# A change to a kernel

A Trainium2 kernel in raw Bass. Each change is traced through the code before it is run; then its result is given, and at the end why.

## The inputs

From the reference program:

~~~python
kernel_name = 'mk_gnn_preln_d1_gnn_r8_a946c1'
~~~

The reference program's inputs, by name, type and shape:

~~~text
x: float32 [12500, 256]
src: int32 [212500]
dst: int32 [212500]
L0_gnn_g0: float32 [256]
L0_gnn_b0: float32 [256]
L0_gnn_W1a: float32 [256, 256]
L0_gnn_b1a: float32 [256]
L0_gnn_g1: float32 [256]
L0_gnn_bt1: float32 [256]
L0_gnn_W1b: float32 [256, 256]
L0_gnn_b1b: float32 [256]
L0_gnn_W2a: float32 [256, 256]
L0_gnn_b2a: float32 [256]
L0_gnn_g2: float32 [256]
L0_gnn_bt2: float32 [256]
L0_gnn_W2b: float32 [256, 256]
L0_gnn_b2b: float32 [256]
~~~

## The kernel

This version passes the check below. Parts that the changes do not touch are left out, as marked.

~~~python
import math
from contextlib import ExitStack
import concourse.bass as bass
from concourse import mybir
P = 128
N = 12500
D = 256
E = 212500
KC = D // P
LN_EPS = 1e-5
BN_EPS = 1e-5
NB = (N + P - 1) // P
NPAD = NB * P
LAST = N - (NB - 1) * P
CH = 7
NCH = NB // CH
LB = NCH // 2
NPAIR = NB // 2
PB = 4
G = 8
GE = G * P
NG = (E + GE - 1) // GE
TAIL = E - (NG - 1) * GE
R = 4
RW = 272
DP = 260
NALL = NG * NB
NC_G = (NG + P - 1) // P
FAR = 1.0e6
PLAIN = 24
FIRST = PLAIN * GE
STEP = 64
STRIDE = GE + STEP
REACH = 95
WIN = STRIDE + 2 * REACH
SHIFTS = 8
NGR = 197
NODES_PER_GROUP = GE * N / E
FIRST_NODE = FIRST * N / E
NODE_TOL = 32
BASE_MAX = float(N - 100)
LEAST = [max(STEP * (g - PLAIN) + FIRST_NODE - NODE_TOL - REACH, g * NODES_PER_GROUP - P) for g in range(NGR)]
MOST = [LEAST[g] + 2 * NODE_TOL + 2 ** SHIFTS for g in range(NGR)]
BLOCK_END = [max(g for g in range(NGR) if LEAST[g] < P * (b + 1)) for b in range(NB)]
BLOCKS_AFTER = [[b for b in range(NB) if BLOCK_END[b] == g] for g in range(NGR)]
BLOCKS_REACHED = [min(NB, int(MOST[g] // P) + 2) for g in range(NGR)]
SLOT = [g % R if g < NGR else R - 2 + (g - NGR) % 2 for g in range(NG)]
SLOT_BEFORE = [max([h for h in range(g) if SLOT[h] == SLOT[g]], default=None) for g in range(NG)]
QUADS = NGR // R
PREP_GROUPS = [(max(PLAIN, c * P), min(NGR, (c + 1) * P)) for c in range(NC_G)]
PREP_STAGES = SHIFTS + 8
PREP_AT = [{i + 2: i for i in range(PREP_STAGES)}, {2 * i + 40: i for i in range(PREP_STAGES)}]
assert NB % (2 * CH) == 0 and TAIL < GE and NG < NC_G * P
assert E - N + FIRST_NODE + NODE_TOL <= NGR * GE and STEP + 2 * REACH < 2 ** SHIFTS
assert len(BLOCKS_AFTER[NGR - 1]) == 2 and max(len(x) for x in BLOCKS_AFTER[:NGR - 1]) == 1
assert max(PREP_AT[0]) < PLAIN - R and max(PREP_AT[1]) < P - R
F32 = mybir.dt.float32
I32 = mybir.dt.int32
ALU = mybir.AluOpType
ACT = mybir.ActivationFunctionType
def build(nc, x, src, dst, g0, b0, W1a, b1a, g1, bt1, W1b, b1b, W2a, b2a, g2, bt2, W2b, b2b, out):
    tables = [nc.dram_tensor(f"node_rows_{i}", (NPAD, D), F32, kind="Internal").ap() for i in range(2)]
    layers = [(W1a, b1a, g1, bt1, W1b, b1b), (W2a, b2a, g2, bt2, W2b, b2b)]
    ctx = ExitStack()
    with ctx:
        def sb(name, shape, dt=F32):
            return ctx.enter_context(nc.sbuf_tensor(name, shape, dt))
        def pb(name, shape):
            return ctx.enter_context(nc.psum_tensor(name, shape, F32))
        def sem(name):
            return ctx.enter_context(nc.semaphore(name))
        acc = sb("acc", [P, (NB + 1) * DP])
        rows = sb("rows", [P, R * G * RW])
        def ring_rows(i, width):
            at = i * NC_G * (GE + 1)
            return rows[:, at:at + NC_G * width].rearrange("p (c e) -> p c e", e=width)
        dst_full = ring_rows(0, GE + 1)
        dst_given = dst_full[:, :, 0:GE]
        node_steps, src_rows, src_above = [ring_rows(i, GE) for i in range(1, 4)]
        edge_ints = sb("edge_ints", [P, NC_G * GE], I32)
# ... lines 81 to 85 left out
        work = sb("work", [P, 2 * NC_G * GE])
        dst_rows = work[:, 0:NC_G * GE].rearrange("p (c e) -> p c e", e=GE)
        edge_tmp = work[:, NC_G * GE:2 * NC_G * GE].rearrange("p (c e) -> p c e", e=GE)
        feat_major = work[:, 4 * D:(4 + CH) * D].rearrange("p (u k f) -> p u k f", k=KC, f=P)
        pre_relu = work[:, (4 + CH) * D:(6 + CH) * D].rearrange("p (u f) -> p u f", f=D)
        WIN_DST, WIN_TMP = 6 * D, 6 * D + WIN + 1
        work_ints = work[:, :].bitcast(I32)
        sp_rows = work[:, 0:2 * DP].rearrange("p (u w) -> p u w", w=DP)
        sp_src = edge_ints[:, NG * G:NG * G + NC_G * P].rearrange("p (c e) -> p c e", e=P)
        win_dst = work_ints[:, WIN_DST:WIN_DST + WIN + 1]
        win_tmp = work_ints[:, WIN_TMP:WIN_TMP + WIN]
        win_src = window_ints[:, 0:WIN]
        group_dst = work[:, WIN_DST:WIN_DST + GE]
        group_tmp = work[:, WIN_TMP:WIN_TMP + GE]
        group_src = window_ints[:, :].bitcast(F32)[:, 0:GE]
# ... lines 101 to 136 left out
        ln_mv = sb("ln_mv", [P, LB, CH, 2])
        ln_var = sb("ln_var", [P, LB, CH])
        ln_root = sb("ln_root", [P, LB, CH])
        ln_half = sb("ln_half", [P, CH])
        ln_scale = sb("ln_scale", [P, LB, CH])
        ln_bias = sb("ln_bias", [P, LB, CH])
        bn_stats = sb("bn_stats", [P, KC, NB * 6])
        bn_mv = sb("bn_mv", [P, KC, 2])
        bn_rstd = sb("bn_rstd", [P, KC])
        bn_scale = sb("bn_scale", [P, KC])
        bn_shift = sb("bn_shift", [P, KC])
        bn_var = sb("bn_var", [P, KC])
        bn_root = sb("bn_root", [P, KC])
# ... lines 150 to 172 left out
        bn_rooted = sem("bn_rooted")
        ln_ready = sem("ln_ready")
        h_ready = sem("h_ready")
        table_stored = sem("table_stored")
        src_transposed = sem("src_transposed")
        src_ready = sem("src_ready")
        sp_landed = sem("sp_landed")
        rest_marked = sem("rest_marked")
        src_plain = sem("src_plain")
        windows_loaded = sem("windows_loaded")
        windows_free = sem("windows_free")
        prep_step = sem("prep_step")
        prep_ready = sem("prep_ready")
# ... lines 186 to 197 left out
        sum_transposed = sem("sum_transposed")
        sum_taken = sem("sum_taken")
        z_done = sem("z_done")
        z_kept = sem("z_kept")
        z_measured = sem("z_measured")
        bn_step = sem("bn_step")
        bn_inverted = sem("bn_inverted")
        bn_fold = sem("bn_fold")
        act_ready = sem("act_ready")
        y_done = sem("y_done")
        y_biased = sem("y_biased")
        y_out = sem("y_out")
        x_again = [sem(f"x_again{i}") for i in range(2)]
        out_stored = sem("out_stored")
        def block_of(b):
            return acc[:, bass.ds(b * DP, D)]
        def half_block(b, k):
            return acc[:, bass.ds(b * DP + k * P, P)]
        def chunk_of(c):
            return acc[:, c * (CH * DP):(c + 1) * (CH * DP)].rearrange("p (k f) -> p k f", f=DP)[:, :, 0:D]
        def dram_chunk(dram, c):
            return dram[c * (CH * P):(c + 1) * (CH * P), :].rearrange("(k p) f -> p k f", p=P)
        def short_chunk(dram, sbuf):
            first = (NCH - 1) * CH * P
            cut = first + (CH - 1) * P
            return ((dram[first:cut, :].rearrange("(k p) f -> p k f", p=P), sbuf[:, 0:CH - 1, :]),
                    (dram[cut:N, :], sbuf[0:LAST, CH - 1, :]))
        def x_slot(i):
            return rows[:, i * CH * D:(i + 1) * CH * D].rearrange("p (k f) -> p k f", f=D)
        def at(table, i):
            return table[0:1, bass.ds(i, 1)]
        def tile_of(slot, t, width):
            return rows[:, (slot * G + t) * RW:(slot * G + t) * RW + width]
        EDGE_PIECES = ((0, P), (P, 64), (P + 64, NG - 1 - P - 64), (NG - 1, 1))
        EDGE_DMAS = 2 * len(EDGE_PIECES) + 1 + 4
        LOW, REST, FULL = FIRST - REACH, P - PLAIN, NGR - 1 - P
        WINDOW_DMAS = (4, 4)
        CONST_DMAS = 6 + 8
        BN = 4
        POOL_LOADED = 4
        POOL_SETUP = 7
        SETUP_CHECKED = 19
        SETUP_LANES = SETUP_CHECKED + 3 + NC_G
        SETUP_FOLDED = SETUP_LANES + 5 + NC_G + 2
        PREP_ROUNDS = 5
        def landed(layer, g):
            before = layer * SLOT.count(SLOT[g]) + SLOT[0:g].count(SLOT[g])
            return (before + 1) * 16
        def edge_rows(of, at, step, n, width):
            return bass.AP(of.tensor, of.offset + at, [[step, n], [1, width]])
        block = ctx.enter_context(nc.Block())
        @block.sync
        def _(sp):
            for c in range(LB):
                sp.dma_start(chunk_of(c), dram_chunk(x, c)).then_inc(x_loaded[c], 16)
            sp.wait_ge(pool_consts, 1)
            for of, to, width in ((dst, dst_int, GE + 1), (src, src_int, GE)):
# ... lines 255 to 258 left out
            for c in range(LB - 1):
                sp.wait_ge(x_loaded[c], 16)
                sp.dma_start(chunk_of(LB + c), dram_chunk(x, LB + c)).then_inc(x_loaded[c], 16)
            sp.wait_ge(x_loaded[LB - 1], 16)
            for dram, sbuf in short_chunk(x, chunk_of(NCH - 1)):
                sp.dma_start(sbuf, dram).then_inc(x_loaded[LB - 1], 16)
            def store_rows(t, c, done, count):
                sp.wait_ge(done, count)
                sp.dma_start(dram_chunk(tables[t], c), chunk_of(c)).then_inc(table_stored, 16)
            for c in range(NCH):
                store_rows(0, c, h_ready, c + 1)
            for i, (wa, _, _, _, wb, bb) in enumerate(layers):
                sp.dma_start(w_a[i][:, :, :], wa.rearrange("(k p) f -> p k f", p=P)).then_inc(consts_loaded, 16)
                sp.dma_start(w_b[i][:, :, :], wb.rearrange("(k p) f -> p k f", p=P)).then_inc(consts_loaded, 16)
                sp.dma_start(bias_b[i][:, :], bb.partition_broadcast(P)).then_inc(consts_loaded, 16)
            for i, v in enumerate((g0, b0, b1a, g1, bt1, b2a, g2, bt2)):
# ... lines 275 to 277 left out
            for of, to, width in ((dst, win_dst, WIN + 1), (src, win_src, WIN)):
                sp.dma_start(to[0:PLAIN, 0:width], edge_rows(of, 0, STRIDE, PLAIN, width)).then_inc(windows_loaded, 16)
                sp.dma_start(to[PLAIN:P, 0:width], edge_rows(of, LOW, STRIDE, REST, width)).then_inc(windows_loaded, 16)
            sp.wait_ge(windows_free, 1)
            for of, to, width in ((dst, win_dst, WIN + 1), (src, win_src, WIN)):
                at_row = LOW + REST * STRIDE
                sp.dma_start(to[0:FULL, 0:width], edge_rows(of, at_row, STRIDE, FULL, width)).then_inc(windows_loaded, 16)
                at_row += FULL * STRIDE
                sp.dma_start(to[FULL:FULL + 1, 0:E - at_row], edge_rows(of, at_row, STRIDE, 1, E - at_row)
                             ).then_inc(windows_loaded, 16)
            sp.wait_ge(src_plain, 1)
            sp.wait_ge(table_stored, 16 * NCH)
            _, found = nc.values_load_multi_w_load_instructions(sp_src[40:41, 0, 0:32], engines=(mybir.EngineType.SP,), min_val=0, max_val=N - 1)
            for i, v in enumerate(found):
                sp.dma_start(sp_rows[i:i + 1, 0, 0:D], tables[0][bass.ds(v, 1), :]).then_inc(sp_landed, 16)
            sp.wait_ge(sp_landed, 16 * 32)
            for c in range(NCH):
                store_rows(1, c, y_out, (c + 1) * CH)
            sp.wait_ge(groups_done, NG + NGR)
            def load_again(c):
                sp.dma_start(x_slot(c % 2), dram_chunk(x, c)).then_inc(x_again[c % 2], 16)
            load_again(0)
            load_again(1)
            for c in range(NCH):
                sp.wait_ge(y_out, NB + (c + 1) * CH)
                if c < NCH - 1:
                    sp.dma_start(dram_chunk(out, c), chunk_of(c)).then_inc(out_stored, 16)
                if c < NCH - 3:
                    load_again(c + 2)
                if c == NCH - 3:
                    for dram, sbuf in short_chunk(x, x_slot(1)):
                        sp.dma_start(sbuf, dram).then_inc(x_again[1], 16)
            for dram, sbuf in short_chunk(out, chunk_of(NCH - 1)):
                sp.dma_start(dram, sbuf).then_inc(out_stored, 16)
            sp.wait_ge(out_stored, 16 * (NCH + 1))
        @block.gpsimd
        def _(pool):
            pool.memset(dst_int[:, NC_G - 1, :], N)
            pool.memset(src_int[:, NC_G - 1, :], 0)
            pool.memset(window_ends[:, :, :], N)
            pool.memset(block_of(NB), 0.0)
# ... lines 319 to 324 left out
            pool.memset(ones[:, :], 1.0)
            pool.memset(acc[:, :].rearrange("p (b f) -> p b f", f=DP)[:, :, D:D + 1], 1.0).then_inc(pool_consts, 1)
            done = 0
            def setup(ins):
                nonlocal done
                ins.then_inc(pool_setup, 1)
                done += 1
# ... lines 332 to 338 left out
            pool.wait_ge(pool_setup, done)
            setup(pool.tensor_tensor(node_steps, dst_given, dst_full[:, :, 1:GE + 1], ALU.subtract))
            setup(pool.tensor_tensor(src_above, src_rows, dst_given, ALU.subtract))
            pool.wait_ge(pool_setup, done)
            setup(pool.tensor_tensor(dst_rows, node_steps, node_steps, ALU.mult))
            assert done == POOL_SETUP
            pool.tensor_copy(sp_src, src_rows[:, :, (G - 1) * P:G * P])
            pool.wait_ge(setup_done, SETUP_FOLDED - 2)
            pool.wait_ge(src_ready, 1)
            pool.memset(rows[:, :].rearrange("p (t w) -> p t w", w=RW)[:, :, D:D + 1], 1.0).then_inc(pool_consts, 1)
            pool.wait_ge(pool_consts, 3)
            def gather(layer):
                pool.wait_ge(table_stored, 16 * NCH * (layer + 1))
                for g in range(NG):
                    slot, before = SLOT[g], SLOT_BEFORE[g]
                    if layer == 0 and g in (PLAIN, P):
                        pool.wait_ge(src_plain, 1 if g == PLAIN else 2)
                    if layer == 0 and g == NGR:
                        pool.wait_ge(rest_marked, 1)
                    if before is not None:
                        pool.wait_ge(groups_done, layer * NG + before + 1)
                    for j in range(G):
                        if before is not None and before >= NGR:
                            pool.wait_ge(tile_landed[slot][j], landed(layer, before))
                        elif before is None and layer and slot >= R - 2:
                            pool.wait_ge(tile_landed[slot][j], landed(0, max(h for h in range(NG) if SLOT[h] == slot)))
                        limits = dict(bounds_check=NPAD - 1, oob_is_err=False) if g >= NGR else {}
                        pool.indirect_dma_start(
                            tile_of(slot, j, D), None, tables[layer][:, :],
                            bass.IndirectOffsetOnAxis(src_all[:, g * G + j:g * G + j + 1], 0), **limits
                        ).then_inc(tile_landed[slot][j], 16)
            gather(0)
            gather(1)
            for slot in range(R - 2, R):
                for j in range(G):
                    pool.wait_ge(tile_landed[slot][j], landed(1, max(h for h in range(NG) if SLOT[h] == slot)))
        @block.tensor
        def _(pe):
            pe.sem_inc(y_done, CH)
            pe.sem_inc(sum_transposed, 2)
            pe.wait_ge(pool_setup, POOL_LOADED)
            def tiles_to_columns(rows_of):
                for c in range(NC_G):
                    for j in range(G):
                        bank = pair_ps[c * (G // 4) + j // 4]
                        mm = pe.transpose(bank[:, (j % 4) * P:(j % 4 + 1) * P], rows_of[:, c, j * P:(j + 1) * P], ident[:, :])
                return mm
            tiles_to_columns(src_rows).then_inc(src_transposed, 1)
            pe.wait_ge(setup_done, SETUP_CHECKED)
            pe.matmul(agg_ps[1][:, 0:8], ones[:, :], checks[:, :], start=True, stop=True).then_inc(setup_products, 1)
# ... lines 389 to 400 left out
            def transpose_pair(q):
                pe.wait_ge(h_ready, (2 * q + 1) // CH + 1)
                if q >= PB:
                    pe.wait_ge(pair_measured, q - PB + 1)
                for u in range(2):
                    for k in range(KC):
                        at_col = (k * 2 + u) * P
                        mm = pe.transpose(pair_ps[q % PB][:, at_col:at_col + P], half_block(2 * q + u, k), ident[:, :])
                mm.then_inc(transposed, 1)
            def shift_product():
                pe.wait_ge(bn_step, BN)
                for k in range(KC):
                    mm = pe.matmul(set_ps[0:1, 0:D], bn_shift[:, k:k + 1], w_a[0][:, k, :], start=(k == 0), stop=(k == KC - 1))
                mm.then_inc(setup_products, 1)
            def walk(layer):
                width = D + 1 if layer == 0 else D
                def sum_group(g):
                    pe.wait_ge(onehot_ready, layer * NGR + g + 1)
                    for t in range(G):
                        pe.wait_ge(tile_landed[g % R][t], landed(layer, g))
                        mm = pe.matmul(agg_ps[g % 2][:, 0:width], onehot[:, g % 2, t, :], tile_of(g % R, t, width),
                                       start=(t == 0), stop=(t == G - 1))
                    mm.then_inc(groups_done, 1)
                def prep_product(c, i):
                    pe.wait_ge(prep_ready, c * (PREP_ROUNDS + 1) + i + 1)
                    if i == 0:
                        pe.matmul(set_ps[:, 0:P], ones[:, :], diag[:, 0, c, :], start=True, stop=False, skip_group_check=True)
                        mm = pe.matmul(set_ps[0:1, P:2 * P], first_block[:, c:c + 1], ident[:, :], start=False, stop=True,
                                       skip_group_check=True)
                    else:
                        of = group_dst if i < 3 else group_src
                        for j in range(4):
                            first = ((i - 1) % 2 * 4 + j) * P
                            mm = pe.transpose(set_ps[:, j * P:(j + 1) * P], of[:, first:first + P], ident[:, :])
                    mm.then_inc(prep_products, 1)
                def transpose_sum(b, par):
                    pe.wait_ge(sum_taken, b + (layer * NB + 1))
                    for k in range(KC):
                        mm = pe.transpose(tr_ps[par][:, k * P:(k + 1) * P], half_block(b, k), ident[:, :])
                    if layer == 0:
                        mm = pe.matmul(tr_ps[par][0:1, D:D + P], acc[:, b * DP + D:b * DP + D + 1], ident[:, :],
                                       start=True, stop=True)
                    mm.then_inc(sum_transposed, 1)
                def first_product(b, par):
                    pe.wait_ge(sum_taken, b + (layer * NB + 3))
                    pe.wait_ge(z_kept, b + (layer * NB + 1))
                    if layer == 0:
                        pe.wait_ge(setup_done, SETUP_FOLDED + 1)
                    for o in range(KC):
                        to, last = mm_ps[par][:, o * P:(o + 1) * P], o == KC - 1
                        for k in range(KC):
                            mm = pe.matmul(to, w_a[layer][:, k, o * P:(o + 1) * P], feat_major[:, par, k, :],
                                           start=(o == 0 and k == 0), stop=(last and k == KC - 1 and layer == 1),
                                           skip_group_check=True)
                        if layer == 0:
                            mm = pe.matmul(to, shift_row[0:1, o * P:(o + 1) * P], degree_row[0:1, par, :], start=False,
                                           stop=last, skip_group_check=True)
                    mm.then_inc(z_done, 1)
                def sum_complete(b):
                    pe.wait_ge(sums_added, 2 * (layer * NGR + BLOCK_END[b] + 1))
                with pe.If(pe.value_load(is_general[0:1, 0:1], min_val=0, max_val=1) == 0):
                    for g in range(NGR + 2):
                        if g < NGR:
                            sum_group(g)
                        for c in range(NC_G if layer == 0 else 0):
                            i = PREP_AT[c].get(g, 0) - (PREP_STAGES - PREP_ROUNDS)
                            if i >= 0:
                                prep_product(c, i)
                        for b in BLOCKS_AFTER[g - 2] if g >= 2 else []:
                            first_product(b, b % 2)
                        for b in BLOCKS_AFTER[g - 1] if 1 <= g <= NGR else []:
                            sum_complete(b)
                            transpose_sum(b, b % 2)
                    pe.sem_inc(groups_done, NG - NGR)
                with pe.If(pe.value_load(is_general[0:1, 0:1], min_val=0, max_val=1) == 1):
                    def sum_pair(n, slot, j, count):
                        pe.wait_ge(pairs_added, n + 1)
                        pe.wait_ge(pairs_placed, n + 1)
                        for t in range(G):
                            pe.wait_ge(tile_landed[slot][t], count)
                            mm = pe.matmul(agg_ps[j][:, 0:width], onehot[:, j, t, :], tile_of(slot, t, width),
                                           start=(t == 0), stop=(t == G - 1))
                        mm.then_inc(pairs_done, 1)
# ... lines 484 to 501 left out
            def second_product(layer):
                for b in range(NB):
                    m = layer * NB + b
                    pe.wait_ge(act_ready, m + 1)
                    pe.wait_ge(y_biased, m + 1)
                    for k in range(KC):
                        mm = pe.matmul(mm_ps[b % 2][:, 0:D], feat_major[:, b % CH, k, :], w_b[layer][:, k, :],
                                       start=(k == 0), stop=(k == KC - 1))
                    mm.then_inc(y_done, 1)
# ... lines 511 to 519 left out
        def _(act):
            act.wait_ge(pool_consts, 1)
            act.dma_start(first_node[:, :], dst[FIRST:FIRST + 1].partition_broadcast(P)).then_inc(edges_loaded, 16)
            def ends_of(at, step, n, apart, count):
                return bass.AP(dst.tensor, dst.offset + at, [[step, n], [apart, count]])
            at_row = LOW + REST * STRIDE
            for to, of in ((window_ends[0:PLAIN, 0, :], ends_of(0, GE, PLAIN, GE - 1, 2)),
                           (window_ends[PLAIN:P, 0, :], ends_of(LOW, STRIDE, REST, WIN - 1, 2)),
                           (window_ends[0:FULL, 1, :], ends_of(at_row, STRIDE, FULL, WIN - 1, 2)),
                           (window_ends[FULL:FULL + 1, 1, 0:1], ends_of(at_row + FULL * STRIDE, STRIDE, 1, 1, 1))):
                act.dma_start(to, of, allow_slow_non_contiguous=True).then_inc(edges_loaded, 16)
            act.sem_inc(z_kept, 2)
            act.sem_inc(sum_taken, 2)
            def ln_root_of(i, k):
                act.wait_ge(ln_measured, i * LB + (k + 1))
                act.activation(ln_root[:, k, :], ln_var[:, k, :], ACT.Sqrt).then_inc(ln_rooted, 1)
            def normalize(i, k):
                act.wait_ge(ln_ready, i * LB + (k + 1))
                for u in range(CH):
                    b = i * (LB * CH) + (k * CH + u)
                    ins = act.activation(block_of(b), block_of(b), ACT.Relu,
                                         bias=ln_bias[:, k, u:u + 1], scale=ln_scale[:, k, u:u + 1])
                ins.then_inc(h_ready, 1)
            for i in range(2):
# ... lines 544 to 547 left out
                normalize(i, LB - 1)
            def bn_root_of(which):
                act.wait_ge(bn_step, which * BN + 2)
                act.activation(bn_root[:, :], bn_var[:, :], ACT.Sqrt).then_inc(bn_rooted, 1)
            act.wait_ge(src_transposed, 1)
            for c in range(NC_G):
                n = min(P, NG - c * P)
# ... lines 555 to 558 left out
            ins.then_inc(src_ready, 1)
            act.wait_ge(consts_loaded, 16 * CONST_DMAS)
            bn_root_of(0)
            def add_self(layer):
                width = D + 1 if layer == 0 else D
                act.wait_ge(self_ready, 2)
                act.wait_ge(table_stored, 16 * NCH * (layer + 1))
                for b in range(NB):
                    if layer == 0:
                        act.wait_ge(transposed, b // 2 + 1)
                    to = acc[:, b * DP:b * DP + width]
                    act.activation(to, to, ACT.Identity, scale=self_scale[:, b:b + 1]).then_inc(self_added, 1)
            def dense(layer):
                bias_a = vec[:, 2 + 3 * layer, :]
                add_self(layer)
                def take_sum(b):
                    act.wait_ge(sum_transposed, layer * NB + b + 3)
                    if layer == 0 and b == 0:
                        act.wait_ge(bn_step, BN)
                    if layer == 0:
                        act.copy(degree_row[0:1, b % 2, :], tr_ps[b % 2][0:1, D:D + P])
                        for k in range(KC):
                            ins = act.activation(feat_major[:, b % 2, k, :], tr_ps[b % 2][:, k * P:(k + 1) * P], ACT.Identity,
                                                 scale=bn_scale[:, k:k + 1])
                    else:
                        ins = act.copy(feat_major[:, b % 2, :, :].rearrange("p k f -> p (k f)"), tr_ps[b % 2][:, 0:D])
                    ins.then_inc(sum_taken, 1)
                def keep_z(b):
                    act.wait_ge(z_done, layer * NB + b + 1)
                    for k in range(KC):
                        ins = act.activation(half_block(b, k), mm_ps[b % 2][:, k * P:(k + 1) * P], ACT.Identity,
                                             bias=bias_a[:, k:k + 1])
                    ins.then_inc(z_kept, 1)
                for b in range(NB):
                    take_sum(b)
                    keep_z(b)
                bn_root_of(layer + 1)
                act.wait_ge(bn_step, (2 + layer) * BN)
                for b in range(NB):
                    act.wait_ge(y_done, layer * NB + b + 1)
                    for k in range(KC):
                        ins = act.activation(feat_major[:, b % CH, k, :], half_block(b, k), ACT.Relu,
                                             bias=bn_shift[:, k:k + 1], scale=bn_scale[:, k:k + 1])
                    ins.then_inc(act_ready, 1)
# ... lines 603 to 605 left out
        def _(dve):
            dve.sem_inc(pairs_added, 2)
            dve.sem_inc(y_biased, 2)
            def inverse_root(stage, r, half, var, root, before, done):
                if stage == 0:
                    dve.reciprocal(r, root).then_inc(newton_step, 1)
                if stage == 1:
                    dve.wait_ge(newton_step, before + 1)
                    dve.scalar_tensor_tensor(half, var, -0.5, r, ALU.mult, ALU.mult).then_inc(newton_step, 1)
                if stage == 2:
                    dve.wait_ge(newton_step, before + 2)
                    dve.tensor_tensor(half, half, r, ALU.mult).then_inc(newton_step, 1)
                if stage == 3:
                    dve.wait_ge(newton_step, before + 3)
                    dve.scalar_tensor_tensor(r, half, 1.5, r, ALU.add, ALU.mult).then_inc(done, 1)
            def ln_measure(i, k):
                dve.wait_ge(x_loaded[k], i * (32 if k == LB - 1 else 16) + 16)
                for u in range(CH):
                    ins = dve.bn_stats(ln_stats[:, u, :], block_of(i * (LB * CH) + (k * CH + u)))
# ... lines 625 to 633 left out
            def ln_finish(i, k, stage):
                if stage == 0:
                    dve.wait_ge(ln_rooted, i * LB + (k + 1))
                if stage < 4:
                    inverse_root(stage, ln_scale[:, k, :], ln_half[:, :], ln_var[:, k, :], ln_root[:, k, :],
                                 i * (3 * LB) + 3 * k, ln_scaled)
                if stage == 4:
                    dve.wait_ge(ln_scaled, i * LB + (k + 1))
                    dve.scalar_tensor_tensor(ln_bias[:, k, :], ln_mv[:, k, :, 0], -1.0, ln_scale[:, k, :],
                                             ALU.mult, ALU.mult).then_inc(ln_ready, 1)
# ... lines 644 to 649 left out
            def setup(ins):
                nonlocal done
                ins.then_inc(setup_done, 1)
                done += 1
# ... lines 654 to 708 left out
            dve.wait_ge(self_ready, 1)
            dve.tensor_scalar(self_scale[:, :], self_tmp[:, :], regular[:, 0:1], 1.0, ALU.mult, ALU.add).then_inc(self_ready, 1)
            dve.wait_ge(setup_products, 3)
            dve.tensor_scalar(in_second[:, :], agg_ps[0][:, 0:NG], part_col[:, 0:1], None, ALU.is_gt)
# ... lines 713 to 718 left out
                for h in range(G // 4):
                    of = pair_ps[c * (G // 4) + h][:, :].rearrange("p (j g) -> p j g", g=P)
                    ins = dve.tensor_copy(to[:, h * 4:h * 4 + 4, :], of[:, :, 0:n])
            ins.then_inc(walk_ready, 1)
            def measure(half, b):
                for k in range(KC):
                    ins = dve.bn_stats(bn_stats[:, k, bass.ds(b * 6, 6)], half(k))
                return ins
            def measure_pair(q):
                dve.wait_ge(transposed, q + 1)
                width = 2 * P if q < NPAIR - 1 else P + LAST
                measure(lambda k: pair_ps[q % PB][:, k * 2 * P:k * 2 * P + width], q).then_inc(pair_measured, 1)
            def scale_and_shift(which, gamma, beta):
                for k in range(KC):
                    ins = dve.bn_aggr(bn_mv[:, k, :], bn_stats[:, k, 0:(NB if which else NPAIR) * 6])
                ins.then_inc(bn_step, 1)
                base = which * BN
                dve.wait_ge(bn_step, base + 1)
                dve.tensor_scalar(bn_var[:, :], bn_mv[:, :, 1], BN_EPS, None, ALU.add).then_inc(bn_step, 1)
                dve.wait_ge(bn_rooted, which + 1)
                for stage in range(4):
                    inverse_root(stage, bn_rstd[:, :], bn_half[:, :], bn_var[:, :], bn_root[:, :], 3 * (NCH + which),
                                 bn_inverted)
                dve.wait_ge(bn_inverted, which + 1)
                dve.tensor_tensor(bn_scale[:, :], bn_rstd[:, :], gamma, ALU.mult).then_inc(bn_step, 1)
                dve.wait_ge(bn_step, base + 3)
                dve.scalar_tensor_tensor(bn_shift[:, :], bn_mv[:, :, 0], -1.0, bn_scale[:, :], ALU.mult, ALU.mult
                                         ).then_inc(bn_fold, 1)
                dve.wait_ge(bn_fold, which + 1)
                dve.tensor_tensor(bn_shift[:, :], bn_shift[:, :], beta, ALU.add).then_inc(bn_step, 1)
                dve.wait_ge(bn_step, base + 4)
            def shift_of_h():
                dve.wait_ge(consts_loaded, 16 * CONST_DMAS)
                dve.wait_ge(pair_measured, NPAIR)
                scale_and_shift(0, vec[:, 0, :], vec[:, 1, :])
                dve.wait_ge(setup_products, 5)
                dve.tensor_copy(shift_row[:, :], set_ps[0:1, 0:D]).then_inc(setup_done, 1)
            def place(layer, g):
                dve.tensor_tensor(onehot[:, g % 2, :, :],
                                  dst_all[:, g * G:(g + 1) * G].unsqueeze(2).to_broadcast([P, G, P]),
                                  lane_ps[:, 0:P].unsqueeze(1).to_broadcast([P, G, P]),
                                  ALU.is_equal).then_inc(onehot_ready, 1)
            steps = 0
            def prep(c, stage):
                lo, hi = PREP_GROUPS[c]
                lanes = slice(lo - c * P, hi - c * P)
                def step(ins):
                    nonlocal steps
                    ins.then_inc(prep_step, 1)
                    steps += 1
                def after():
                    dve.wait_ge(prep_step, steps)
                def tiles_from_columns(to, h):
                    of = set_ps[:, :].rearrange("p (j g) -> p j g", g=P)[:, :, lanes]
                    return dve.tensor_copy(to[:, lo * G:hi * G].rearrange("p (g j) -> p j g", j=G)[:, h * 4:h * 4 + 4, :], of)
# ... lines 774 to 838 left out
            def mark_rest():
                rest = src_all[:, NGR * G:NG * G]
                dve.wait_ge(src_ready, 1)
                dve.tensor_scalar(rest, rest, beyond[:, 0:1], None, ALU.add).then_inc(rest_marked, 1)
            def begin_walk(layer):
                with dve.If(dve.value_load(is_general[0:1, 0:1], min_val=0, max_val=1) == 0):
                    place(layer, 0)
                    place(layer, 1)
            def walk(layer):
                width = D + 1 if layer == 0 else D
                def add_group(g):
                    col = dve.value_load(at(group_col, g), min_val=0, max_val=(NB - 1) * DP)
                    dve.wait_ge(groups_done, layer * NG + g + 1)
                    dve.wait_ge(sums_added, 2 * (layer * NGR + g))
                    dve.wait_ge(self_added, layer * NB + BLOCKS_REACHED[g])
                    for of, lanes in ((col, in_first), (col + DP, in_second)):
                        to = acc[:, bass.ds(of, width)]
                        dve.scalar_tensor_tensor(to, agg_ps[g % 2][:, 0:width], lanes[:, g:g + 1], to,
                                                 ALU.mult, ALU.add).then_inc(sums_added, 1)
                def measure_kept(b):
                    dve.wait_ge(z_kept, b + (layer * NB + 3))
                    return measure(lambda k: half_block(b, k), b)
                with dve.If(dve.value_load(is_general[0:1, 0:1], min_val=0, max_val=1) == 0):
                    for g in range(NGR + 4):
                        if g < NGR:
                            add_group(g)
                            if g + 2 < NGR:
                                place(layer, g + 2)
                            for c in range(NC_G if layer == 0 else 0):
                                if g in PREP_AT[c]:
                                    prep(c, PREP_AT[c][g])
                        for b in BLOCKS_AFTER[g - 4] if g >= 4 else []:
                            if b < NB - 1:
                                measure_kept(b)
                with dve.If(dve.value_load(is_general[0:1, 0:1], min_val=0, max_val=1) == 1):
                    dve.wait_ge(self_added, (layer + 1) * NB)
                    if layer == 0:
                        dve.wait_ge(windows_loaded, 16 * WINDOW_DMAS[0])
                        dve.sem_inc(windows_free, 1)
                        dve.sem_inc(src_plain, NC_G)
                        dve.wait_ge(windows_loaded, 16 * sum(WINDOW_DMAS))
                    with dve.Fori(0, NG) as g:
                        with dve.Fori(0, NB // 2) as i:
                            for j in range(2):
                                dve.scalar_tensor_tensor(
                                    onehot[:, j, :, :],
                                    dst_all[:, bass.ds(g * G, G)].unsqueeze(2).to_broadcast([P, G, P]),
                                    block_start[:, bass.ds(i * 2 + j, 1)],
                                    iota_row[:, :].unsqueeze(1).to_broadcast([P, G, P]),
                                    ALU.subtract, ALU.is_equal).then_inc(pairs_placed, 1)
                            for j in range(2):
                                n = g * NB + i * 2 + (layer * NALL + j)
                                dve.wait_ge(pairs_done, n + 1)
                                dve.wait_ge(pairs_added, n + 2)
                                to = acc[:, bass.ds((i * 2 + j) * DP, width)]
                                dve.tensor_tensor(to, to, agg_ps[j][:, 0:width], ALU.add).then_inc(pairs_added, 1)
                    dve.wait_ge(pairs_added, (layer + 1) * NALL + 2)
                    with dve.Fori(0, NB - 1) as b:
                        measure_kept(b)
                dve.wait_ge(z_kept, (layer + 1) * NB + 2)
                measure(lambda k: half_block(NB - 1, k)[:, 0:LAST], NB - 1).then_inc(z_measured, 1)
            def dense(layer):
                dve.wait_ge(z_measured, layer + 1)
                scale_and_shift(layer + 1, vec[:, 3 + 3 * layer, :], vec[:, 4 + 3 * layer, :])
                for b in range(NB):
                    par, c, u = b % 2, b // CH, b % CH
                    if layer == 1 and u == 0:
                        dve.wait_ge(x_again[c % 2], 16 * (c // 2 + 1 + (c == NCH - 1)))
                    dve.wait_ge(y_done, layer * NB + b + 1 + CH)
                    dve.tensor_tensor(pre_relu[:, par, :], mm_ps[par][:, 0:D], bias_b[layer][:, :], ALU.add
                                      ).then_inc(y_biased, 1)
                    dve.wait_ge(y_biased, layer * NB + b + 3)
                    if layer == 0:
                        dve.tensor_scalar(block_of(b), pre_relu[:, par, :], 0.0, None, ALU.max).then_inc(y_out, 1)
                    else:
                        dve.scalar_tensor_tensor(block_of(b), pre_relu[:, par, :], 0.0, x_slot(c % 2)[:, u, :],
                                                 ALU.max, ALU.add).then_inc(y_out, 1)
            dve.wait_ge(walk_ready, 1)
            begin_walk(0)
# ... lines 918 to 926 left out
_INS = ["x", "src", "dst"] + [f"L0_gnn_{n}" for n in
                              ("g0", "b0", "W1a", "b1a", "g1", "bt1", "W1b", "b1b", "W2a", "b2a", "g2", "bt2", "W2b", "b2b")]
def kernel(**inputs):
# ... lines 930 to 934 left out
    for name in _INS:
        a = np.ascontiguousarray(inputs[name])
        arrays[f"in_{name}"] = a
        aps.append(nc.dram_tensor(f"in_{name}", a.shape, mybir.dt.from_np(a.dtype), kind="ExternalInput").ap())
    out = nc.dram_tensor("out_0", (N, D), F32, kind="ExternalOutput").ap()
# ... lines 940 to 943 left out
~~~

## The check

Each version is built for the chip and then run in the instruction-level simulator with its race detector on. The run must end, and the outputs must be finite and agree with the reference within bounds. A version can fail by a data race, a semaphore race, a deadlock, NaN or inf, wrong values, a read of memory that it has not written, or a refusal by the build. The simulator fills memory that was never written with NaN and refuses most reads of bytes that still belong to an earlier tile. The race detector takes semaphore waits and drains, with what follows from them, as order. Queue order serves between TensorE's matmuls and transposes, except in the row-tile case below; on another engine it does not order a compute instruction's write after an earlier compute instruction's read, whatever the distance. It also counts as data races, when nothing orders them, two engines on one PSUM bank and 32-partition quadrant, reads included; two matmuls from different row tiles of one tiling mode into one bank and quadrant; and two Pool instructions in which different Q7 cores both read or both write the same 16 partitions, the cores being counted from each operand's start partition. A wait on an engine's compute instruction covers its earlier compute instructions. Most reads of SBUF or PSUM bytes last written under another tensor's name are refused, padding included.

## Change 1, to the kernel above

~~~diff
--- before.py
+++ after.py
@@ -50,9 +50,11 @@
 PREP_GROUPS = [(max(PLAIN, c * P), min(NGR, (c + 1) * P)) for c in range(NC_G)]
 PREP_STAGES = SHIFTS + 8
 PREP_AT = [{i + 2: i for i in range(PREP_STAGES)}, {2 * i + 40: i for i in range(PREP_STAGES)}]
+BN_EARLY = NB - 4
+LAST_PIECES = [(0, 3), (3, 5), (5, 6), (6, 7)]
 assert NB % (2 * CH) == 0 and TAIL < GE and NG < NC_G * P
 assert E - N + FIRST_NODE + NODE_TOL <= NGR * GE and STEP + 2 * REACH < 2 ** SHIFTS
-assert len(BLOCKS_AFTER[NGR - 1]) == 2 and max(len(x) for x in BLOCKS_AFTER[:NGR - 1]) == 1
+assert BLOCK_END[BN_EARLY - 1] + 4 < NGR and len(BLOCKS_AFTER[NGR - 1]) == 2 and max(len(x) for x in BLOCKS_AFTER[:NGR - 1]) == 1
 assert max(PREP_AT[0]) < PLAIN - R and max(PREP_AT[1]) < P - R
 F32 = mybir.dt.float32
 I32 = mybir.dt.int32
@@ -90,8 +92,6 @@
         pre_relu = work[:, (4 + CH) * D:(6 + CH) * D].rearrange("p (u f) -> p u f", f=D)
         WIN_DST, WIN_TMP = 6 * D, 6 * D + WIN + 1
         work_ints = work[:, :].bitcast(I32)
-        sp_rows = work[:, 0:2 * DP].rearrange("p (u w) -> p u w", w=DP)
-        sp_src = edge_ints[:, NG * G:NG * G + NC_G * P].rearrange("p (c e) -> p c e", e=P)
         win_dst = work_ints[:, WIN_DST:WIN_DST + WIN + 1]
         win_tmp = work_ints[:, WIN_TMP:WIN_TMP + WIN]
         win_src = window_ints[:, 0:WIN]
@@ -140,7 +140,7 @@
         ln_half = sb("ln_half", [P, CH])
         ln_scale = sb("ln_scale", [P, LB, CH])
         ln_bias = sb("ln_bias", [P, LB, CH])
-        bn_stats = sb("bn_stats", [P, KC, NB * 6])
+        bn_stats = sb("bn_stats", [P, KC, 3 + NB * 6])
         bn_mv = sb("bn_mv", [P, KC, 2])
         bn_rstd = sb("bn_rstd", [P, KC])
         bn_scale = sb("bn_scale", [P, KC])
@@ -176,7 +176,6 @@
         table_stored = sem("table_stored")
         src_transposed = sem("src_transposed")
         src_ready = sem("src_ready")
-        sp_landed = sem("sp_landed")
         rest_marked = sem("rest_marked")
         src_plain = sem("src_plain")
         windows_loaded = sem("windows_loaded")
@@ -201,6 +200,7 @@
         z_kept = sem("z_kept")
         z_measured = sem("z_measured")
         bn_step = sem("bn_step")
+        bn_early = sem("bn_early")
         bn_inverted = sem("bn_inverted")
         bn_fold = sem("bn_fold")
         act_ready = sem("act_ready")
@@ -233,6 +233,7 @@
         LOW, REST, FULL = FIRST - REACH, P - PLAIN, NGR - 1 - P
         WINDOW_DMAS = (4, 4)
         CONST_DMAS = 6 + 8
+        TABLE_DMAS = [16 * NCH, 16 * (2 * NCH - 1 + len(LAST_PIECES))]
         BN = 4
         POOL_LOADED = 4
         POOL_SETUP = 7
@@ -265,6 +266,15 @@
             def store_rows(t, c, done, count):
                 sp.wait_ge(done, count)
                 sp.dma_start(dram_chunk(tables[t], c), chunk_of(c)).then_inc(table_stored, 16)
+            def store_last(dram, stored, first):
+                for at_block, end in LAST_PIECES:
+                    sp.wait_ge(y_out, first + (NCH - 1) * CH + end)
+                    rows_of = dram[((NCH - 1) * CH + at_block) * P:min(dram.shape[0], ((NCH - 1) * CH + end) * P), :]
+                    if rows_of.shape[0] % P:
+                        to, of = rows_of, chunk_of(NCH - 1)[0:LAST, at_block, :]
+                    else:
+                        to, of = rows_of.rearrange("(k p) f -> p k f", p=P), chunk_of(NCH - 1)[:, at_block:end, :]
+                    sp.dma_start(to, of).then_inc(stored, 16)
             for c in range(NCH):
                 store_rows(0, c, h_ready, c + 1)
             for i, (wa, _, _, _, wb, bb) in enumerate(layers):
@@ -285,31 +295,24 @@
                 at_row += FULL * STRIDE
                 sp.dma_start(to[FULL:FULL + 1, 0:E - at_row], edge_rows(of, at_row, STRIDE, 1, E - at_row)
                              ).then_inc(windows_loaded, 16)
-            sp.wait_ge(src_plain, 1)
-            sp.wait_ge(table_stored, 16 * NCH)
-            _, found = nc.values_load_multi_w_load_instructions(sp_src[40:41, 0, 0:32], engines=(mybir.EngineType.SP,), min_val=0, max_val=N - 1)
-            for i, v in enumerate(found):
-                sp.dma_start(sp_rows[i:i + 1, 0, 0:D], tables[0][bass.ds(v, 1), :]).then_inc(sp_landed, 16)
-            sp.wait_ge(sp_landed, 16 * 32)
-            for c in range(NCH):
+            for c in range(NCH - 1):
                 store_rows(1, c, y_out, (c + 1) * CH)
+            store_last(tables[1], table_stored, 0)
             sp.wait_ge(groups_done, NG + NGR)
             def load_again(c):
                 sp.dma_start(x_slot(c % 2), dram_chunk(x, c)).then_inc(x_again[c % 2], 16)
             load_again(0)
             load_again(1)
-            for c in range(NCH):
+            for c in range(NCH - 1):
                 sp.wait_ge(y_out, NB + (c + 1) * CH)
-                if c < NCH - 1:
-                    sp.dma_start(dram_chunk(out, c), chunk_of(c)).then_inc(out_stored, 16)
+                sp.dma_start(dram_chunk(out, c), chunk_of(c)).then_inc(out_stored, 16)
                 if c < NCH - 3:
                     load_again(c + 2)
                 if c == NCH - 3:
                     for dram, sbuf in short_chunk(x, x_slot(1)):
                         sp.dma_start(sbuf, dram).then_inc(x_again[1], 16)
-            for dram, sbuf in short_chunk(out, chunk_of(NCH - 1)):
-                sp.dma_start(dram, sbuf).then_inc(out_stored, 16)
-            sp.wait_ge(out_stored, 16 * (NCH + 1))
+            store_last(out, out_stored, NB)
+            sp.wait_ge(out_stored, 16 * (NCH - 1 + len(LAST_PIECES)))
         @block.gpsimd
         def _(pool):
             pool.memset(dst_int[:, NC_G - 1, :], N)
@@ -342,13 +345,12 @@
             pool.wait_ge(pool_setup, done)
             setup(pool.tensor_tensor(dst_rows, node_steps, node_steps, ALU.mult))
             assert done == POOL_SETUP
-            pool.tensor_copy(sp_src, src_rows[:, :, (G - 1) * P:G * P])
             pool.wait_ge(setup_done, SETUP_FOLDED - 2)
             pool.wait_ge(src_ready, 1)
             pool.memset(rows[:, :].rearrange("p (t w) -> p t w", w=RW)[:, :, D:D + 1], 1.0).then_inc(pool_consts, 1)
             pool.wait_ge(pool_consts, 3)
             def gather(layer):
-                pool.wait_ge(table_stored, 16 * NCH * (layer + 1))
+                pool.wait_ge(table_stored, TABLE_DMAS[layer])
                 for g in range(NG):
                     slot, before = SLOT[g], SLOT_BEFORE[g]
                     if layer == 0 and g in (PLAIN, P):
@@ -414,9 +416,11 @@
                 mm.then_inc(setup_products, 1)
             def walk(layer):
                 width = D + 1 if layer == 0 else D
-                def sum_group(g):
+                def sum_group(g, beside=()):
                     pe.wait_ge(onehot_ready, layer * NGR + g + 1)
                     for t in range(G):
+                        if t in beside:
+                            beside[t]()
                         pe.wait_ge(tile_landed[g % R][t], landed(layer, g))
                         mm = pe.matmul(agg_ps[g % 2][:, 0:width], onehot[:, g % 2, t, :], tile_of(g % R, t, width),
                                        start=(t == 0), stop=(t == G - 1))
@@ -459,18 +463,31 @@
                 def sum_complete(b):
                     pe.wait_ge(sums_added, 2 * (layer * NGR + BLOCK_END[b] + 1))
                 with pe.If(pe.value_load(is_general[0:1, 0:1], min_val=0, max_val=1) == 0):
-                    for g in range(NGR + 2):
-                        if g < NGR:
+                    def complete(b):
+                        sum_complete(b)
+                        transpose_sum(b, b % 2)
+                    def first_products(g):
+                        for b in BLOCKS_AFTER[g]:
+                            first_product(b, b % 2)
+                    def completes(g):
+                        for b in BLOCKS_AFTER[g]:
+                            complete(b)
+                    for g in range(NGR):
+                        if g < NGR - 1:
                             sum_group(g)
+                        else:
+                            sum_group(g, {1: lambda: completes(NGR - 2), 2: lambda: first_products(NGR - 3),
+                                          4: lambda: first_products(NGR - 2)})
                         for c in range(NC_G if layer == 0 else 0):
                             i = PREP_AT[c].get(g, 0) - (PREP_STAGES - PREP_ROUNDS)
                             if i >= 0:
                                 prep_product(c, i)
-                        for b in BLOCKS_AFTER[g - 2] if g >= 2 else []:
-                            first_product(b, b % 2)
-                        for b in BLOCKS_AFTER[g - 1] if 1 <= g <= NGR else []:
-                            sum_complete(b)
-                            transpose_sum(b, b % 2)
+                        if 2 <= g < NGR - 1:
+                            first_products(g - 2)
+                        if 1 <= g < NGR - 1:
+                            completes(g - 1)
+                    completes(NGR - 1)
+                    first_products(NGR - 1)
                     pe.sem_inc(groups_done, NG - NGR)
                 with pe.If(pe.value_load(is_general[0:1, 0:1], min_val=0, max_val=1) == 1):
                     def sum_pair(n, slot, j, count):
@@ -562,7 +579,7 @@
             def add_self(layer):
                 width = D + 1 if layer == 0 else D
                 act.wait_ge(self_ready, 2)
-                act.wait_ge(table_stored, 16 * NCH * (layer + 1))
+                act.wait_ge(table_stored, TABLE_DMAS[layer])
                 for b in range(NB):
                     if layer == 0:
                         act.wait_ge(transposed, b // 2 + 1)
@@ -589,8 +606,12 @@
                         ins = act.activation(half_block(b, k), mm_ps[b % 2][:, k * P:(k + 1) * P], ACT.Identity,
                                              bias=bias_a[:, k:k + 1])
                     ins.then_inc(z_kept, 1)
-                for b in range(NB):
+                for b in range(NB - 2):
                     take_sum(b)
+                    keep_z(b)
+                for b in range(NB - 2, NB):
+                    take_sum(b)
+                for b in range(NB - 2, NB):
                     keep_z(b)
                 bn_root_of(layer + 1)
                 act.wait_ge(bn_step, (2 + layer) * BN)
@@ -722,15 +743,20 @@
             ins.then_inc(walk_ready, 1)
             def measure(half, b):
                 for k in range(KC):
-                    ins = dve.bn_stats(bn_stats[:, k, bass.ds(b * 6, 6)], half(k))
+                    ins = dve.bn_stats(bn_stats[:, k, bass.ds(b * 6 + 3, 6)], half(k))
                 return ins
+            def place_of(b):
+                return (b - BN_EARLY) % NB
             def measure_pair(q):
                 dve.wait_ge(transposed, q + 1)
                 width = 2 * P if q < NPAIR - 1 else P + LAST
                 measure(lambda k: pair_ps[q % PB][:, k * 2 * P:k * 2 * P + width], q).then_inc(pair_measured, 1)
             def scale_and_shift(which, gamma, beta):
+                if which:
+                    dve.wait_ge(bn_early, 3 * which)
                 for k in range(KC):
-                    ins = dve.bn_aggr(bn_mv[:, k, :], bn_stats[:, k, 0:(NB if which else NPAIR) * 6])
+                    of = bn_stats[:, k, 0:3 + (NB - BN_EARLY) * 6] if which else bn_stats[:, k, 3:3 + NPAIR * 6]
+                    ins = dve.bn_aggr(bn_mv[:, k, :], of)
                 ins.then_inc(bn_step, 1)
                 base = which * BN
                 dve.wait_ge(bn_step, base + 1)
@@ -855,9 +881,17 @@
                         to = acc[:, bass.ds(of, width)]
                         dve.scalar_tensor_tensor(to, agg_ps[g % 2][:, 0:width], lanes[:, g:g + 1], to,
                                                  ALU.mult, ALU.add).then_inc(sums_added, 1)
-                def measure_kept(b):
+                def measure_kept(b, at_place):
                     dve.wait_ge(z_kept, b + (layer * NB + 3))
-                    return measure(lambda k: half_block(b, k), b)
+                    return measure(lambda k: half_block(b, k), at_place)
+                def sum_early():
+                    count = float(BN_EARLY * P)
+                    dve.memset(bn_stats[:, :, 0:1], count).then_inc(bn_early, 1)
+                    for k in range(KC):
+                        ins = dve.bn_aggr(bn_stats[:, k, 1:3], bn_stats[:, k, 3 + (NB - BN_EARLY) * 6:3 + NB * 6])
+                    ins.then_inc(bn_early, 1)
+                    dve.wait_ge(bn_early, 3 * layer + 2)
+                    dve.tensor_scalar(bn_stats[:, :, 2], bn_stats[:, :, 2], count, None, ALU.mult).then_inc(bn_early, 1)
                 with dve.If(dve.value_load(is_general[0:1, 0:1], min_val=0, max_val=1) == 0):
                     for g in range(NGR + 4):
                         if g < NGR:
@@ -869,7 +903,9 @@
                                     prep(c, PREP_AT[c][g])
                         for b in BLOCKS_AFTER[g - 4] if g >= 4 else []:
                             if b < NB - 1:
-                                measure_kept(b)
+                                measure_kept(b, place_of(b))
+                        if g == NGR - 1:
+                            sum_early()
                 with dve.If(dve.value_load(is_general[0:1, 0:1], min_val=0, max_val=1) == 1):
                     dve.wait_ge(self_added, (layer + 1) * NB)
                     if layer == 0:
@@ -893,10 +929,13 @@
                                 to = acc[:, bass.ds((i * 2 + j) * DP, width)]
                                 dve.tensor_tensor(to, to, agg_ps[j][:, 0:width], ALU.add).then_inc(pairs_added, 1)
                     dve.wait_ge(pairs_added, (layer + 1) * NALL + 2)
-                    with dve.Fori(0, NB - 1) as b:
-                        measure_kept(b)
+                    with dve.Fori(0, BN_EARLY) as b:
+                        measure_kept(b, b + (NB - BN_EARLY))
+                    sum_early()
+                    for b in range(BN_EARLY, NB - 1):
+                        measure_kept(b, place_of(b))
                 dve.wait_ge(z_kept, (layer + 1) * NB + 2)
-                measure(lambda k: half_block(NB - 1, k)[:, 0:LAST], NB - 1).then_inc(z_measured, 1)
+                measure(lambda k: half_block(NB - 1, k)[:, 0:LAST], place_of(NB - 1)).then_inc(z_measured, 1)
             def dense(layer):
                 dve.wait_ge(z_measured, layer + 1)
                 scale_and_shift(layer + 1, vec[:, 3 + 3 * layer, :], vec[:, 4 + 3 * layer, :])
~~~

### Trace

1. The hunks, in order.
 - Constants: `BN_EARLY = NB - 4` = 94, `LAST_PIECES`, and a wider assert.
 - `sp_rows`, `sp_src`, `sp_landed`, the SP probe loads and the Pool copy go.
 - `bn_stats` grows to 3 + 98*6 = 591 floats per k; semaphore `bn_early` is new.
 - `TABLE_DMAS` and `store_last` split the last chunk into four DMAs, for `tables[1]` and `out`. Pool and ACT wait on `TABLE_DMAS[layer]`.
 - PE: `sum_group(g, beside)` and a new order of completes and first products (`tr_ps`, `mm_ps`, `agg_ps`).
 - ACT: the last two blocks do both `take_sum`, then both `keep_z`.
 - DVE: `measure` shifts by 3, `place_of`, `sum_early`, and aggregation over 27 floats.

2. Constants. N = 12500 gives NB = 98, LAST = 84, NCH = 14. For late groups LEAST[g] = 64g − 217.35. BLOCK_END[92] = 189, [93] = 191 (64g < 12249.35), [94] = 193, [95] = 195, [96] = [97] = 196. The assert asks 191 + 4 < 197 and holds. BLOCKS_AFTER[192] and [194] are empty; [196] has two blocks.

3. Removed probe. `sp_src` and `sp_rows` have no other printed reader. With them go SP's waits on `src_plain` and `table_stored` >= 224. Are the layer 1 stores still ordered after the first 14? They wait for `y_out`, which needs `self_added` blocks, and ACT's `add_self` waits `table_stored` >= 224. Pool's gather waits for the same count, and `y_out` follows from its tiles. No new increment can meet those waits. The Pool copy carried no increment, so every `pool_setup` count stands.

4. `store_last`. Table pieces wait `y_out` >= 94, 96, 97, 98. The table has 12544 rows, so piece (6,7) has 128 rows and takes the rearranged path. On `out` the last piece is rows 12416:12500, 84 rows, and `chunk_of(13)[0:84, 6, :]` matches. `table_stored` ends at 16*(14+13+4) = 496 = `TABLE_DMAS[1]`. `out_stored` ends at 16*17, as waited. Both waits take the full total. Unwritten rows are not involved: all 98 blocks are in SBUF.

5. PE order, first trips. At g = 1 `completes(0)`, at g = 2 `first_products(0)` and then `completes(1)`: the same order as before. At g = 195, `first_products(193)` does b = 94 and `completes(194)` is empty.

6. PE at g = 196. After tile 0, `completes(195)` waits `sums_added` >= 392 in layer 0. DVE reaches that after group 195, whose `groups_done` 196 is already given. `transpose_sum(95)` wants `sum_taken` >= 96, which is `take_sum(93)`. At t = 4, `first_product(95)` wants `sum_taken` >= 98 and `z_kept` >= 96; ACT passes `keep_z(94)` on the product issued at g = 195, then takes sum 95. No cycle. The transposes and products go to `tr_ps[1]` and `mm_ps[1]`, amid the open accumulation in `agg_ps[0]`. Could a start flag clear its bits? Only if they shared a bank. Allocation lines are left out; the previous order already had these tensors live together with the other parity of `agg_ps`.

7. PE tail against ACT. `completes(196)` transposes 96 (`sum_taken` >= 97) and 97 (>= 98). `first_product(96)` needs 99 and `z_kept` 97; 97 needs 100 and 98. ACT has done `keep_z(95)`, giving `z_kept` 98, before either late take. `take_sum(97)` overwrites `feat_major[1]` and `degree_row[1]`, last read by product 95; ACT has waited `z_done` for 95. Block 96 of layer 0 is the same with parity 0. This section closes. The general branch's PE lines are partly left out (walk).

8. Statistics layout. `place_of(94..97)` = 0..3, offsets 3..27; `place_of(0..93)` = 4..97, offsets 27..591. `sum_early` reads 27:591, exactly the 94 blocks. The Fori form `b + 4` agrees. A `bn_stats` result is two triples here; the added triple is (12032, mean, var*12032), and 94*128 = 12032. The final read 0:27 is nine triples, total 12500 samples. The Trainium skill does not say the triple's fields or whether an odd number is legal; count, mean and count times variance in threes is the consistent reading. The pair path reads 3:297, exactly 49 places.

9. `bn_early`. Per layer memset +1, second aggregate +1, scaling +1. The scaling waits 3*layer + 2, so it follows both aggregates; `scale_and_shift(which)` waits 3 or 6. Layer 1's memset and new measures overwrite bytes read in layer 0, but `bn_step` and `bn_early` waits lie between. The operands are SBUF fp32 and legal for the Vector engine.

10. Does anything order block 93's `bn_stats` before the early `bn_aggr`? Block 93 is measured at g = 195, after `add_group(195)`. In `add_group(196)`, `sums_added` >= 392 covers only instructions up to `add_group(195)`'s second, before the measurement. `groups_done` 197 does not depend on it either. So no printed semaphore covers this read after write. Blocks up to 92 (g = 193) are covered.

11. What stands between them: the two 257-wide (or 256-wide) `scalar_tensor_tensor` of group 196 and the memset, three Vector instructions. The Trainium skill's Vector page finds the stale read for consecutive operations and says one intervening operation removes it. The check denies queue order expressly to a write after an earlier read; this pair is a read after a write, at distance three. Values therefore come out right; whether the detector accepts it is the open question.

12. Later DVE trips. g = 197 measures 94 (`z_kept` >= 97), g = 199 measures 95, g = 200 measures 96, each reachable. The last measurement waits `z_kept` 100 and `z_measured` covers them all before the aggregate.

13. Weighing. Counts, stores, PE and ACT order and statistics arithmetic close. The riskiest access is the early aggregate's read of block 93's statistics, closed only by the intervening `add_group(196)` instructions and the memset, not by a wait. The forecast leans to a pass, with a data race there as the main alternative.

Verdict before the run: it passes the check (chance of passing: 64 in 100).

### Result

The version failed with a data race.

~~~text
RaceCondition: Single-core race (core 0)
READ(bn_stats) without proper synchronization with prior op WRITE(bn_stats) which is DVE instruction #1319, but this READ is only synchronized with DVE instructions through #1318.
Prior Instruction I-33248 : DVE BNStats wait:S[z_kept]>=96 out=[dt.float32@bn_stats_set+585:[[1182, 128], [1, 6]]] in=[dt.float32@acc_set+24180:[[25740, 128], [1, 128]]] 
Current Instruction I-33275 : DVE BNStatsAggregate out=[dt.float32@bn_stats_set+1:[[1182, 128], [1, 2]]] in=[dt.float32@bn_stats_set+27:[[1182, 128], [1, 564]]] 
~~~

## Trying a fix

Step 10 found this read: #1319 is block 93's `bn_stats` (`z_kept` >= 96, offset 27 + 93*6 = 585); the aggregate reads 27:591, ordered only through #1318. The memset follows that measurement on the Vector queue, so waiting for its `bn_early` increment covers both branches.

~~~diff
--- before.py
+++ after.py
@@ -888,4 +888,5 @@
                     count = float(BN_EARLY * P)
                     dve.memset(bn_stats[:, :, 0:1], count).then_inc(bn_early, 1)
+                    dve.wait_ge(bn_early, 3 * layer + 1)
                     for k in range(KC):
                         ins = dve.bn_aggr(bn_stats[:, k, 1:3], bn_stats[:, k, 3 + (NB - BN_EARLY) * 6:3 + NB * 6])
~~~

The wait is met by the memset, which is queued after block 93's measurement, and a wait on an engine's compute instruction covers its earlier compute instructions. The counts stay 1, 2, 3 and 4, 5, 6 over the two layers, and later increments come after the wait, so no deadlock or semaphore race should arise. What the first fault may still hide is the final aggregate over nine triples or the reordered tail on PE and ACT; a pass is likelier. Chance of passing: 80 in 100.

The patched version passed the check.

The pass confirms the cause and shows that the new wait, the counts and the nine-triple aggregate satisfy the check, though no chip ran the patched version. The patch cures the race that the check reports: the aggregate now waits for an increment that comes after block 93's measurement, and the aggregate still stands before the last four blocks are measured. The general branch calls the same `sum_early()`; no separate result for it is shown.

## Why change 1 failed

The check's rule decides: semaphore waits and drains, with what follows from them, give order, and queue order serves between TensorE's matmuls and transposes, except in the row-tile case, not for a Vector read after a Vector write. Before the change, `dve.wait_ge(z_measured, layer + 1)` stood before every layer's aggregate and covered all earlier measurements.

On a chip, the Trainium skill's Vector page reports stale reads between consecutive operations, removed by one intervening operation. Here several intervene, so likely only the checker objects.

The trace in hindsight. Step 10 found the exact pair and wrote "So no printed semaphore covers this read after write." Step 11 then weakened it: the check "denies queue order expressly to a write after an earlier read; this pair is a read after a write". That took the named case as the only one denied, though the check accepts "semaphore waits and drains, with what follows from them" and grants queue order to TensorE's matmuls and transposes, except in the row-tile case. The code shows the habit too: `dve.wait_ge(bn_step, base + 1)` guards a Vector read of the Vector engine's own `bn_aggr` output.

Step 13 and the verdict carried this over by calling the access closed by the instructions between. Step 11's three count only from the k = 1 `bn_stats`; between the reported k = 0 write and its read that instruction lies as well, which makes four Vector instructions. Step 8 accepted the general branch's layout, but no step asked about order there, where the measuring loop runs straight into `sum_early()` without a wait.

To carry over. When a Vector read is moved earlier than the wait that covered its inputs, find for the last input written a drain, or a wait whose count needs that write or a later Vector compute instruction; intervening instructions alone do not count as order in this check, whatever they do on the chip.
